# A change to a kernel

A Trainium2 kernel in raw Bass. Each change is traced through the code before it is run; then its result is given, and at the end why.

## The inputs

From the reference program:

~~~python
kernel_name = 'mk_seq_postln_d1_jaxref_r8_41e9c8'
~~~

The reference program's inputs, by name, type and shape:

~~~text
L0_attn_x: float32 [1, 2048, 128]
L0_attn_Wq: float32 [128, 128]
L0_attn_Wk: float32 [128, 128]
L0_attn_Wv: float32 [128, 128]
L0_ffn_wqkv: float32 [2, 128, 1536]
L0_ffn_q_scale: float32 [2, 64]
L0_ffn_k_scale: float32 [2, 64]
L0_ffn_wo: float32 [2, 512, 128]
L0_ffn_ln_g: float32 [2, 128]
L0_ffn_ln_b: float32 [2, 128]
L0_ffn_w1: float32 [2, 128, 682]
L0_ffn_b1: float32 [2, 682]
L0_ffn_w2: float32 [2, 341, 128]
L0_ffn_b2: float32 [2, 128]
~~~

## The kernel

This version passes the check below. Parts that the changes do not touch are left out, as marked.

~~~python
import concourse.bass as bass
from concourse import mybir
from contextlib import ExitStack
import numpy as np
P = 128
N = 2048
TILES = N // P
D = 128
DEPTH = 2
HEADS = 8
DH = 64
PAIRS = HEADS // 2
WINDOW = 64
INNER = HEADS * DH
HID = int(D * 4 * 2 / 3)
CHUNKS = [(c, min(P, HID - c)) for c in range(0, HID, P)]
GROUP = 512
GROUPS = N // GROUP
AHEAD = 5
NEG = -3.0e38
EPS = 1e-5
NORM_BANK = (1, 2, 3, 7)
NORM_PARTS = (slice(0, 2), slice(2, 16))
HALVES = ((0, 64), (64, 128))
def build(nc, x, w_qkv1, rope1, w_qkv, q_scale, k_scale, w_o, ln_g, ln_b, w_1, b_1, w_2, b_2, xpos, out):
    F = mybir.dt.float32
    R = mybir.dt.float32r
    BF = mybir.dt.bfloat16
    ALU = mybir.AluOpType
    ACT = mybir.ActivationFunctionType
    AX = mybir.AxisListType
    ctx = ExitStack()
    with ctx:
        def sb(name, shape, dt=F):
            return ctx.enter_context(nc.sbuf_tensor(name, shape, dt))
        def sem(name):
            return ctx.enter_context(nc.semaphore(name))
        ident = sb("ident", [P, P])
        ident_bf = sb("ident_bf", [P, P], BF)
        centre = sb("centre", [P, P])
        average = sb("average", [P, P])
# ... lines 42 to 55 left out
        x0 = sb("x0", [P, N + 1])
        xa = sb("xa", [P, N + 1])
        xb = sb("xb", [P, N + 1])
# ... lines 59 to 74 left out
        bias = sb("bias", [P, 2])
        rsum = sb("rsum", [P, 2])
        rinv = sb("rinv", [P, 2])
        hs_hi, hs_lo = (sb(f"hs_{n}", [P, 2, P], R) for n in ("hi", "lo"))
        v_tmp = sb("v_tmp", [P, 2, INNER])
        v_dram = nc.dram_tensor("v_dram", (TILES, P, INNER), F, kind="Internal").ap()
# ... lines 81 to 99 left out
        eps = sb("eps", [P, 1])
        hc, rs, hn, sqf = (arena[:, N * a:N * (a + 1)] for a in range(4))
# ... lines 102 to 106 left out
        ps = ctx.enter_context(nc.psum_tensor("ps", [P, 8, 512], F))
# ... lines 108 to 119 left out
        s_ve, s_eps = sem("var_eps"), sem("eps_made")
        s_x0p, s_x0a, s_x0v = sem("x0_in_psum"), sem("x0_saved_by_scalar"), sem("x0_saved_by_vector")
        s_hs, s_hl, s_proj, s_sq, s_qs, s_vsv, s_ks, s_ss = [sem(n) for n in (
            "hs_high_staged", "hs_low_staged", "qkv_in_psum", "squared", "q_saved", "v_saved", "k_saved", "sumsq_made")]
# ... lines 124 to 128 left out
        s_pt, s_pte, s_pv, s_oe, s_y, s_xb = [sem(n) for n in (
            "probs_transposed", "pt_saved", "pv_in_psum", "ot_saved", "attn_y", "xb_made")]
        s_vout = [sem("v_written_0"), sem("v_written_1")]
        s_vst = [sem("v_staged_0"), sem("v_staged_1")]
        s_cp, s_hc, s_sqf, s_vp2, s_ln, s_rs, s_hr, s_hn = [sem(n) for n in (
            "centred_in_psum", "centred_saved", "centred_squared", "var_in_psum", "var_log", "rstd_row", "hn_scaled", "hn_made")]
        s_g, s_a, s_ge, s_gu, s_y2, s_xf = [sem(n) for n in (
            "gate_in_psum", "value_in_psum", "gelu_made", "gated", "ffn_y", "ffn_out")]
# ... lines 137 to 140 left out
        def after(eng, semaphore, value):
            if not isinstance(value, int) or value > 0:
                eng.wait_ge(semaphore, value)
        def tiles_in_pairs(eng, first, loop_from, loop_to, last, step):
            for t in range(first, loop_from):
                step(t, t % 2)
            with eng.Fori(loop_from // 2, loop_to // 2) as pair:
                for u in range(2):
                    step(2 * pair + u, u)
            for t in range(loop_to, last):
                step(t, t % 2)
        def staged(l, t, u):
            layer = 16 * (3 * TILES // 2 - (1 - u))
            return layer * l + 24 * (t - u) + (48 if u else 32)
        def keys1(i):
            return min(P * (i + 1) + 1, N)
        LOTS = []
        ends1 = []
# ... lines 159 to 167 left out
        def lots_of(i):
            return range(ends1[i - 1] if i else 0, ends1[i])
        def await_saved1(eng, lot):
            if lot >= 0:
                _, _, who, count = LOTS[lot]
                eng.wait_ge(s_te1[who], count)
        def save1(eng, copy, lot):
            _, keys, who, _ = LOTS[lot]
            eng.wait_ge(s_t1, lot + 1)
            after(eng, s_pv1, lot - 1)
            if keys is None:
                ins = copy(ptx[0:1, :], ps[0:1, 4 + lot % 2, 0:P])
            else:
                m = P * len(keys)
                ins = copy(ptb[:, lot % 2, 0:m], ps[:, 4 + lot % 2, 0:m])
            ins.then_inc(s_te1[who], 1)
# ... lines 184 to 186 left out
        def _(sp):
# ... lines 188 to 211 left out
            def load_tables():
                for c in range(2):
                    for s in range(2):
                        sp.dma_start(scaled[:, c, s], xpos[c, s].rearrange("(t p) d -> p t d", p=P)).then_inc(s_tab, 16)
            sp.wait_ge(s_x0p, GROUPS)
            load_tables()
            for l in range(DEPTH):
                def write_v(t, u):
                    sp.wait_ge(s_vsv, TILES * l + t + 1)
                    sp.dma_start(v_dram[bass.ds(t, 1)].rearrange("o p n -> p (o n)"), v_tmp[:, u, :]).then_inc(s_vout[u], 16)
# ... lines 222 to 224 left out
                def stage(t, u):
                    T = TILES * l + t
                    after(sp, s_pv, T - 1)
                    sp.dma_start(vs[:, u, :], v_dram[bass.ds(t, 1)].rearrange("o p n -> p (o n)")).then_inc(s_vst[u], 16)
                    sp.dma_start(vm[0:64, u, :], v_dram[bass.ds(t, 1), 0:64].rearrange("o p n -> p (o n)")).then_inc(s_vst[u], 16)
                    if not (isinstance(t, int) and t == 0):
                        sp.dma_start(vm[64:128, u, :], v_dram[bass.ds(t - 1, 1), 64:128].rearrange("o p n -> p (o n)")).then_inc(s_vst[u], 16)
# ... lines 232 to 244 left out
        def _(pool):
            g = nc.gpsimd
            steps = [0]
            def chain(ins):
                steps[0] += 1
                ins.then_inc(s_cchain, 1)
                pool.wait_ge(s_cchain, steps[0])
# ... lines 252 to 254 left out
            chain(g.tensor_copy(ident_bf[:], ident[:]))
            g.memset(x0[0:64, N:N + 1], 0.0).then_inc(s_id, 1)
            pool.wait_ge(s_id, 1)
            chain(g.memset(mask1[:], 0.0))
            chain(g.affine_select(out=mask1[:], in_=mask1[:], compare_op=ALU.is_ge, fill=NEG, base=1,
# ... lines 260 to 275 left out
            for buffer in (xa, xb):
                chain(g.memset(buffer[64:128, 0:1], 0.0))
            g.memset(x0[64:128, 0:1], 0.0).then_inc(s_const, 1)
            pool.wait_ge(s_const, 1)
            splits = [0]
            def split(hi, lo, w, semaphore):
                g.tensor_copy(hi, w).then_inc(s_wsplit, 1)
                splits[0] += 1
                pool.wait_ge(s_wsplit, splits[0])
                g.tensor_tensor(lo, w, hi.bitcast(F), ALU.subtract).then_inc(semaphore, 1)
            def split_wqkv(l):
                pool.wait_ge(s_wqkv, 16 * (l + 1))
                after(pool, s_proj, 3 * TILES * l)
                split(wqkv_hi[:], wqkv_lo[:], wqkv[:], s_wq)
            def split_w12(l):
                pool.wait_ge(s_wrest, 16 * 28)
                after(pool, s_y2, GROUPS * l)
                split(w1_hi[:], w1_lo[:], w1[:, l], s_w12)
                for c, (o, m) in enumerate(CHUNKS):
                    split(w2_hi[0:m, c], w2_lo[0:m, c], w2[0:m, l, c], s_w12)
            split_wqkv(0)
            split_w12(0)
            pool.wait_ge(s_qks, 64)
            for l in range(DEPTH):
                src = xa if l else x0
                if l:
                    pool.wait_ge(s_xf, 2 * GROUPS * l)
                def stage_h(t, u):
                    T = TILES * l + t
                    if l == 0 and isinstance(t, int) and t in (0, 2):
                        pool.wait_ge(s_x0a, 2 * t or 1)
                        pool.wait_ge(s_x0v, 2 * t or 1)
                    after(pool, s_proj, 3 * (T - 1))
                    g.tensor_copy(hs_hi[:, u, :], src[:, bass.ds(P * t, P)]).then_inc(s_hs, 1)
                def scale_tables(t):
                    row = bass.ds(t, 1)
                    cos, sin = (scaled[:, c, :, row, :].rearrange("p s o d -> p s (o d)") for c in range(2))
                    g.tensor_tensor(cos, cos, qkscale[:, l], ALU.mult).then_inc(s_scaled, 1)
                    for h in range(2):
                        o, i = slice(32 * h, 32 * h + 32), slice(32 * (1 - h), 32 * (1 - h) + 32)
                        g.tensor_tensor(sin[:, :, o], sin[:, :, o], qkscale[:, l, :, i], ALU.mult).then_inc(s_scaled, 1)
# ... lines 317 to 320 left out
                tiles_in_pairs(pool, 4, 4, TILES - 4, TILES - 4, stage_h)
                pool.wait_ge(s_tab, 64 * (l + 1))
                for t in range(4):
                    stage_h(TILES - 4 + t, t % 2)
                    if t < 3:
                        scale_tables(t)
                def front(t, T):
                    pool.wait_ge(s_scaled, 3 * T + 3)
                    pool.wait_ge(s_qn, T + 1)
                    after(pool, s_tt, 2 * T)
                    g.tensor_tensor(tc.rearrange("p (s h) d -> p s h d", s=2), qn.rearrange("p (s h) d -> p s h d", s=2),
                                    scaled[:, 0, :, bass.ds(t, 1), :].to_broadcast([P, 2, HEADS, DH]),
                                    ALU.mult).then_inc(s_tc, 1)
# ... lines 334 to 336 left out
                def step(t, u):
                    T = TILES * l + t
                    if not (isinstance(t, int) and t + 2 >= TILES):
                        front(t + 2, T + 2)
                    if not (isinstance(t, int) and t < 0):
                        pool.wait_ge(s_inv, T + 1)
                        after(pool, s_pt, 2 * T)
                        g.tensor_tensor(pr.rearrange("p (b k) -> p b k", b=8), sc[u].rearrange("p (b k) -> p b k", b=8),
                                        sinv[:, :, None].to_broadcast([P, 8, P]), ALU.mult).then_inc(s_pn, 1)
                        if not (isinstance(t, int) and t + AHEAD >= TILES):
                            scale_tables(t + AHEAD)
# ... lines 348 to 352 left out
                for j in range(GROUPS):
                    part = slice(GROUP * j, GROUP * (j + 1))
                    pool.wait_ge(s_nhi, GROUPS * l + j + 1)
                    g.tensor_tensor(hn_lo[:, part], hn[:, part], hn_hi[:, part].bitcast(F), ALU.subtract).then_inc(s_nlo, 1)
            pool.wait_ge(s_nlo, GROUPS * DEPTH)
# ... lines 358 to 365 left out
        def _(pe):
# ... lines 367 to 409 left out
            def transpose1(lot):
                i, keys, _, _ = LOTS[lot]
                await_saved1(pe, lot - 2)
                bank = 4 + lot % 2
                if keys is None:
                    ins = tr(ps[0:1, bank, 0:P], pbuf[:, i % 2, P * (i + 1):P * (i + 1) + 1], ident[:])
                else:
                    for a, k in enumerate(keys):
                        ins = tr(ps[:, bank, P * a:P * (a + 1)], pbuf[:, i % 2, P * k:P * (k + 1)], ident[:])
                ins.then_inc(s_t1, 1)
            def product1(lot):
                i, keys, _, _ = LOTS[lot]
                await_saved1(pe, lot)
                if keys is None:
                    pe.wait_ge(s_vx[(i + 1) // 4], 16)
                    ins = mm(ps[:, 6 + i % 2, 0:P], ptx[0:1, :], vx[0:1, i + 1, :], start=False, stop=True)
                else:
                    for a, k in enumerate(keys):
                        ins = mm(ps[:, 6 + i % 2, 0:P], ptb[:, lot % 2, P * a:P * (a + 1)], v1[:, k, :],
                                 start=k == 0, stop=lot == ends1[i] - 1 and a == len(keys) - 1)
                ins.then_inc(s_pv1, 1)
# ... lines 431 to 462 left out
            for l in range(DEPTH):
                pe.wait_ge(s_wq, l + 1)
                def project(t, u):
                    T = TILES * l + t
                    if l == 0 and isinstance(t, int) and t == 1:
                        pe.wait_ge(s_x0a, 2)
                        pe.wait_ge(s_x0v, 2)
                    pe.wait_ge(s_hs, T + 1)
                    pe.wait_ge(s_hl, T + 1)
                    after(pe, s_vsv, T - 1)
                    after(pe, s_ks, T - 1)
                    for a in range(3):
                        part = slice(INNER * a, INNER * (a + 1))
                        mm(ps[:, 3 * u + a, :], hs_hi[:, u, :], wqkv_hi[:, part], start=True, stop=False)
                        mm(ps[:, 3 * u + a, :], hs_hi[:, u, :], wqkv_lo[:, part], start=False, stop=False)
                        mm(ps[:, 3 * u + a, :], hs_lo[:, u, :], wqkv_hi[:, part], start=False, stop=True).then_inc(s_proj, 1)
# ... lines 479 to 481 left out
                def transposes(t, T, u):
                    pe.wait_ge(s_qr, T + 1)
                    after(pe, s_qev, T)
                    after(pe, s_xb, 2 * (T - 3))
                    for s, bank in ((1, 0), (0, 1)):
                        for g in range(PAIRS):
                            c = INNER * s + P * g
                            ins = tr(ps[:, bank, P * g:P * (g + 1)], qr[:, c:c + P], ident[:])
                        ins.then_inc(s_tt, 1)
# ... lines 491 to 510 left out
                def transpose_probs(t, T):
                    pe.wait_ge(s_pn, T + 1)
                    for b in range(2):
                        for a in range(4):
                            c = 512 * b + P * a
                            ins = tr(ps[:, 4 + b, P * a:P * (a + 1)], pr[:, c:c + P], ident[:])
                        ins.then_inc(s_pt, 1)
                def values(t, T, u):
                    pe.wait_ge(s_vst[u], staged(l, t, u))
                    after(pe, s_oe, 2 * T)
                    for b in range(2):
                        pe.wait_ge(s_pte, 2 * T + b + 1)
                        for a in range(4):
                            g, w = 2 * b + a // 2, a % 2
                            c = 512 * b + P * a
                            ins = mm(ps[:, 6 + b, P * a:P * (a + 1)], (vs if w else vm)[:, u, P * g:P * (g + 1)], pt2[:, c:c + P],
                                     start=True, stop=True)
                    ins.then_inc(s_pv, 1)
                def project_out(t, T, kept):
                    pe.wait_ge(s_kev, kept)
                    pe.wait_ge(s_oe, 2 * T + 2)
                    for g in range(PAIRS):
                        ins = mm(ps[:, 0, 0:P], wo[:, l, g, :], ot[:, g, :], start=g == 0, stop=g == PAIRS - 1)
                    ins.then_inc(s_y, 1)
                def centred(j):
                    pe.wait_ge(s_xb, 2 * (TILES * l + 4 * j + 4))
                    mm(ps[:, NORM_BANK[j], :], centre[:], xb[:, GROUP * j:GROUP * (j + 1)], start=True, stop=True).then_inc(s_cp, 1)
                def variance(j):
                    pe.wait_ge(s_sqf, GROUPS * l + j + 1)
                    mm(ps[:, NORM_BANK[j], :], average[:], sqf[:, GROUP * j:GROUP * (j + 1)], start=True, stop=True).then_inc(s_vp2, 1)
                def step(t, u):
                    T = TILES * l + t
                    exact = isinstance(t, int)
                    ahead = not (exact and t + 1 >= TILES)
                    if not (exact and not 0 <= t < TILES):
                        scores(t, T, u)
                    if not (exact and t < 2):
                        values(t - 2, T - 2, u)
                    if ahead:
                        transposes(t + 1, T + 1, 1 - u)
                    if exact and t == TILES:
                        pe.wait_ge(s_qev, TILES * (l + 1))
                        centred(0)
                    if not (exact and not 1 <= t <= TILES):
                        transpose_probs(t - 1, T - 1)
                    if exact and t == TILES:
                        pe.wait_ge(s_exp, 8 * TILES * (l + 1))
                        centred(1)
                    if exact and t == TILES + 1:
                        for j in range(3):
                            variance(j)
                    if not (exact and t < 2):
                        project_out(t - 2, T - 2, T + 2 if ahead else TILES * (l + 1))
                    if exact and t == TILES:
                        centred(2)
                tiles_in_pairs(pe, -1, 2, TILES - 2, TILES + 2, step)
                centred(3)
                variance(3)
                pe.wait_ge(s_ln, GROUPS * (l + 1))
                def one_pass(o, w, x, start, stop):
                    mm(o, w[0], x[0], start=start, stop=False)
                    mm(o, w[0], x[1], start=False, stop=False)
                    return mm(o, w[1], x[0], start=False, stop=stop)
                def up(j, J):
                    part = slice(GROUP * j, GROUP * (j + 1))
                    h = (hn_hi[:, part], hn_lo[:, part])
                    pe.wait_ge(s_nlo, J + 1)
                    for c, (o, m) in enumerate(CHUNKS):
                        after(pe, s_gu, 3 * (J - 1) + c + 1)
                        for bank, f, semaphore in ((2 * c, HID + o, s_g), (2 * c + 1, o, s_a)):
                            one_pass(ps[0:m, bank, :], (w1_hi[:, f:f + m], w1_lo[:, f:f + m]), h, True, True).then_inc(semaphore, 1)
                def down(j, J):
                    after(pe, s_xf, 2 * J)
                    for c, (o, m) in enumerate(CHUNKS):
                        part = slice(GROUP * c, GROUP * (c + 1))
                        pe.wait_ge(s_glo, 3 * J + c + 1)
                        ins = one_pass(ps[:, 6, :], (w2_hi[0:m, c, :], w2_lo[0:m, c, :]), (gu_hi[0:m, part], gu_lo[0:m, part]),
                                       c == 0, c == len(CHUNKS) - 1)
                    ins.then_inc(s_y2, 1)
                pe.wait_ge(s_w12, 4 * (l + 1))
                def final_transposes(j):
                    if j == GROUPS - 1:
                        pe.wait_ge(s_fs3, 2)
                    else:
                        pe.wait_ge(s_fs, 2 * (j + 1))
                    after(pe, s_fcopy, j)
                    for t in range(4):
                        ins = tr(ps[:, 7, P * t:P * (t + 1)], fin[:, GROUP * j + P * t:GROUP * j + P * (t + 1)], ident[:])
                    ins.then_inc(s_ft, 1)
# ... lines 600 to 611 left out
        def _(act):
            act_fn = nc.scalar.activation
            for j in range(GROUPS):
                act.wait_ge(s_xtp, j + 1)
                act_fn(xt[:, GROUP * j:GROUP * (j + 1)], ps[:, j, :], ACT.Copy).then_inc(s_xt, 1)
            def save_v1(j):
                act.wait_ge(s_vp, j + 1)
                act_fn(v1[:, 4 * j:4 * j + 4, :].rearrange("p t d -> p (t d)"), ps[:, 4, :], ACT.Copy).then_inc(s_v, 1)
# ... lines 620 to 637 left out
            for j in range(GROUPS):
                act.wait_ge(s_x0p, j + 1)
                act_fn(x0[0:64, GROUP * j:GROUP * (j + 1)], ps[0:64, 4 + j, :], ACT.Copy).then_inc(s_x0a, 1)
            for l in range(DEPTH):
                def project(t, u):
                    T = TILES * l + t
                    qk = qk_all[:, bass.ds(t, 1), :, :].rearrange("p o h d -> p (o h d)")
                    act.wait_ge(s_proj, 3 * T + 1)
                    after(act, s_ss, T - 1)
                    act_fn(sq[:, u, 0:INNER], ps[:, 3 * u, :], ACT.Square).then_inc(s_sq, 1)
                    act_fn(qk[:, 0:INNER], ps[:, 3 * u, :], ACT.Copy).then_inc(s_qs, 1)
                    act.wait_ge(s_proj, 3 * T + 3)
                    after(act, s_vout[u], 8 * (T - u))
                    act_fn(v_tmp[:, u, :], ps[:, 3 * u + 2, :],
                           ACT.Copy).then_inc(s_vsv, 1)
                    act.wait_ge(s_ks, T + 1)
                    act_fn(sq[:, u, INNER:2 * INNER], qk[:, INNER:2 * INNER], ACT.Square).then_inc(s_sq, 1)
                def root(n):
                    tiles = NORM_PARTS[n]
                    act.wait_ge(s_nm, 2 * l + n + 1)
                    act_fn(ssm[:, tiles], ssm[:, tiles], ACT.Sqrt).then_inc(s_nq, 1)
                tiles_in_pairs(act, 0, 2, TILES - 2, TILES - 2, project)
                root(0)
# ... lines 661 to 663 left out
                def transposed(t, T, u):
                    act.wait_ge(s_tt, 2 * T + 1)
                    act_fn(kring[:, :, u:u + 3:2, :], ps[:, 0, :].rearrange("p (g a k) -> p g a k", g=PAIRS, a=2),
                           ACT.Copy).then_inc(s_kev, 1)
                    act.wait_ge(s_tt, 2 * T + 2)
                    for h, (a, b) in enumerate(HALVES):
                        ins = act_fn(qbd[a:b, :, :, h, :], ps[a:b, 1, :].rearrange("p (g w q) -> p g w q", g=PAIRS, w=2), ACT.Copy)
                        if h:
                            ins.then_inc(s_qev, 1)
                def exponentials(t, T, u):
                    after(act, s_pn, T - 1)
                    after(act, s_inv, T)
                    for c in range(8):
                        if c % 4 == 0:
                            act.wait_ge(s_mx, 2 * T + c // 4 + 1)
                        act_fn(sc[u][:, P * c:P * (c + 1)], ps[:, 2 + c // 4, P * (c % 4):P * (c % 4 + 1)], ACT.Exp,
                               bias=smax[:, c:c + 1], accum_out=ssum[:, c:c + 1]).then_inc(s_exp, 1)
                def save_pt(t, T, u):
                    after(act, s_pv, T)
                    for b in range(2):
                        act.wait_ge(s_pt, 2 * T + b + 1)
                        act_fn(pt2[:, 512 * b:512 * (b + 1)], ps[:, 4 + b, :], ACT.Copy).then_inc(s_pte, 1)
                def save_centred(j):
                    act.wait_ge(s_cp, GROUPS * l + j + 1)
                    centred = ps[:, NORM_BANK[j], :]
                    act_fn(hc[:, GROUP * j:GROUP * (j + 1)], centred, ACT.Copy).then_inc(s_hc, 1)
                    act_fn(sqf[:, GROUP * j:GROUP * (j + 1)], centred, ACT.Square).then_inc(s_sqf, 1)
                def variance_logs(a, b):
                    act.wait_ge(s_vp2, GROUPS * l + b)
                    for j in range(a, b):
                        act_fn(rs[:, GROUP * j:GROUP * (j + 1)], ps[:, NORM_BANK[j], :], ACT.Ln, bias=eps[:, 0:1]).then_inc(s_ln, 1)
                def step(t, u):
                    T = TILES * l + t
                    exact = isinstance(t, int)
                    if not (exact and not 0 <= t < TILES):
                        exponentials(t, T, u)
                    if not (exact and t + 1 >= TILES):
                        transposed(t + 1, T + 1, 1 - u)
                    if exact and t == TILES:
                        save_centred(0)
                    if not (exact and t < 1):
                        save_pt(t - 1, T - 1, 1 - u)
                    if exact and t == TILES:
                        save_centred(1)
                        save_centred(2)
                tiles_in_pairs(act, -1, 2, TILES - 2, TILES + 1, step)
                def hn_high(j):
                    part = slice(GROUP * j, GROUP * (j + 1))
                    act.wait_ge(s_hn, GROUPS * l + j + 1)
                    act_fn(hn_hi[:, part], hn[:, part], ACT.Copy).then_inc(s_nhi, 1)
                def gelu(J, c):
                    m = CHUNKS[c][1]
                    act.wait_ge(s_g, 3 * J + c + 1)
                    act_fn(ge[0:m, GROUP * c:GROUP * (c + 1)], ps[0:m, 2 * c, :], ACT.Gelu,
                           bias=b1[0:m, l, 1, c:c + 1]).then_inc(s_ge, 1)
                def gated_high(J, c):
                    m, part = CHUNKS[c][1], slice(GROUP * c, GROUP * (c + 1))
                    act.wait_ge(s_gu, 3 * J + c + 1)
                    after(act, s_y2, J)
                    act_fn(gu_hi[0:m, part], gu[0:m, part], ACT.Copy).then_inc(s_ghi, 1)
                def final_copy(j):
                    act.wait_ge(s_ft, j + 1)
                    act_fn(y_out[:, 4 * j:4 * j + 4, :].rearrange("p t d -> p (t d)"), ps[:, 7, :], ACT.Copy).then_inc(s_fcopy, 1)
                variance_logs(0, 3)
                save_centred(3)
                variance_logs(3, 4)
                for j in range(GROUPS):
                    part = slice(GROUP * j, GROUP * (j + 1))
                    act.wait_ge(s_ln, GROUPS * l + j + 1)
                    act_fn(rs[:, part], rs[:, part], ACT.Exp, scale=-0.5).then_inc(s_rs, 1)
                hn_high(0)
                for j in range(GROUPS):
                    J = GROUPS * l + j
                    if j + 1 < GROUPS:
                        hn_high(j + 1)
# ... lines 739 to 746 left out
                if l == DEPTH - 1:
                    final_copy(2)
                    act.wait_ge(s_ve, 3)
                    act_fn(std[:, 0:12], std[:, 0:12], ACT.Sqrt).then_inc(s_sd, 1)
            act.wait_ge(s_ve, 4)
            act_fn(std[:, 12:16], std[:, 12:16], ACT.Sqrt).then_inc(s_sd, 1)
        @block.vector
        def _(dve):
            v = nc.vector
            v.memset(eps[:], EPS).then_inc(s_eps, 1)
            def rope1_chunk(j):
                part = slice(GROUP * j, GROUP * (j + 1))
                dve.wait_ge(s_rope[j], 16)
                for s, dst in enumerate((qt, kt)):
# ... lines 761 to 763 left out
                    for r in range(2):
                        v.tensor_tensor(rope_tmp[:, r, :], ps[:, 4 + 2 * s + r, :], rope[:, r, part],
                                        ALU.mult).then_inc(s_rsn if r else s_rc, 1)
                    dve.wait_ge(s_rc, n + 1)
                    dve.wait_ge(s_rsn, n + 1)
                    v.tensor_tensor(dst[:, part], rope_tmp[:, 0, :], rope_tmp[:, 1, :], ALU.add).then_inc(s_qkt, 1)
            def maximum1(i):
                dve.wait_ge(s_s1, i + 1)
                after(dve, s_e1, i - 1)
                v.tensor_reduce(nmax[:, i % 2:i % 2 + 1], ps[:, 0:4, :].rearrange("p b n -> p (b n)")[:, 0:keys1(i)],
                                AX.X, ALU.max, negate=True).then_inc(s_m1, 1)
                dve.wait_ge(s_m1, i + 1)
                v.tensor_scalar(bias[:, i % 2:i % 2 + 1], nmax[:, i % 2:i % 2 + 1], SCALE1, None, ALU.mult).then_inc(s_b1, 1)
            def residual1(i):
                v.reciprocal(rinv[:, i % 2:i % 2 + 1], rsum[:, i % 2:i % 2 + 1]).then_inc(s_ri1, 1)
                dve.wait_ge(s_ri1, i + 1)
                dve.wait_ge(s_pv1, ends1[i])
                v.scalar_tensor_tensor(x_tok[:, i, :], ps[:, 6 + i % 2, 0:P], rinv[:, i % 2:i % 2 + 1], x_tok[:, i, :],
                                       ALU.mult, ALU.add).then_inc(s_o1, 1)
                dve.wait_ge(s_o1, i + 1)
                v.bn_stats(stats[:, i, :], x_tok[:, i, :]).then_inc(s_bs, 1)
                dve.wait_ge(s_bs, i + 1)
                v.bn_aggr(mean_var[:, i, :], stats[:, i, :]).then_inc(s_ba, 1)
            def inverse_std(n, tiles):
                var_eps(n, tiles)
                invert_std(n, tiles)
            def var_eps(n, tiles):
                dve.wait_ge(s_ba, TILES * (n // 2) + tiles.stop)
                v.tensor_scalar(std[:, tiles], mean_var[:, tiles, 1], EPS, None, ALU.add).then_inc(s_ve, 1)
            def invert_std(n, tiles):
                dve.wait_ge(s_sd, n + 1)
                v.reciprocal(rstd[:, tiles], std[:, tiles]).then_inc(s_rd, 1)
                dve.wait_ge(s_rd, n + 1)
            def normalise1(t):
                v.tensor_scalar(x_tok[:, t, :], x_tok[:, t, :], mean_var[:, t, 0:1], rstd[:, t:t + 1],
                                ALU.subtract, ALU.mult).then_inc(s_ln1, 1)
            def save_x0(j):
                dve.wait_ge(s_x0p, j + 1)
                v.tensor_copy(x0[64:128, GROUP * j + 1:GROUP * (j + 1) + 1], ps[64:128, 4 + j, :]).then_inc(s_x0v, 1)
            for j in range(2):
                rope1_chunk(j)
# ... lines 805 to 832 left out
            def final_tile(t):
                return ps[:, 7, P * (t % 4):P * (t % 4 + 1)] if t >= 12 else y_out[:, t, :]
            def final_stats(j):
                if j == 3:
                    dve.wait_ge(s_ft, j + 1)
                else:
                    dve.wait_ge(s_fcopy, j + 1)
                for t in range(4 * j, 4 * j + 4):
                    v.bn_stats(stats[:, t, :], final_tile(t)).then_inc(s_bs, 1)
                for t in range(4 * j, 4 * j + 4):
                    dve.wait_ge(s_bs, TILES + t + 1)
                    v.bn_aggr(mean_var[:, t, :], stats[:, t, :]).then_inc(s_ba, 1)
            def final_norm(t):
                v.tensor_scalar(y_out[:, t, :], final_tile(t), mean_var[:, t, 0:1], rstd[:, t:t + 1],
                                ALU.subtract, ALU.mult).then_inc(s_fo, 1)
            for l in range(DEPTH):
                src = xa if l else x0
                def stage_low(t, u):
                    T = TILES * l + t
                    if l == 0 and isinstance(t, int) and t == 2:
                        dve.wait_ge(s_x0a, GROUPS)
                        dve.wait_ge(s_x0v, GROUPS)
                    dve.wait_ge(s_hs, T + 1)
                    after(dve, s_proj, 3 * (T - 1))
                    v.tensor_tensor(hs_lo[:, u, :], src[:, bass.ds(P * t, P)], hs_hi[:, u, :].bitcast(F), ALU.subtract).then_inc(s_hl, 1)
                def project(t, u):
                    T = TILES * l + t
                    if not (isinstance(t, int) and t + 1 >= TILES):
                        stage_low(t + 1, 1 - u)
                    dve.wait_ge(s_proj, 3 * T + 2)
                    v.tensor_copy(qk_all[:, bass.ds(t, 1), HEADS:2 * HEADS, :].rearrange("p o h d -> p (o h d)"),
                                  ps[:, 3 * u + 1, :]).then_inc(s_ks, 1)
                    if not (isinstance(t, int) and t == 0):
                        sum_squares(t - 1, 1 - u)
                def sum_squares(t, u):
                    T = TILES * l + t
                    dve.wait_ge(s_sq, 2 * T + 2)
                    v.tensor_reduce(ss[:, bass.ds(t, 1), :].rearrange("p o h -> p (o h)"), sq[:, u, :].rearrange("p (h d) -> p h d", d=DH),
                                    AX.X, ALU.add).then_inc(s_ss, 1)
                if l:
                    dve.wait_ge(s_xf, 2 * GROUPS * l)
                else:
                    dve.wait_ge(s_x0a, 1)
                stage_low(0, 0)
                def clip(n):
                    tiles = NORM_PARTS[n]
                    dve.wait_ge(s_ss, TILES * l + tiles.stop)
                    v.tensor_scalar(ssm[:, tiles], ss[:, tiles], 1e-24, None, ALU.max).then_inc(s_nm, 1)
                def invert_norm(n):
                    tiles = NORM_PARTS[n]
                    dve.wait_ge(s_nq, 2 * l + n + 1)
                    v.reciprocal(rn[:, tiles], ssm[:, tiles]).then_inc(s_nr, 1)
                    dve.wait_ge(s_nr, 2 * l + n + 1)
                tiles_in_pairs(dve, 0, 2, TILES - 2, TILES - 2, project)
                clip(0)
                project(TILES - 2, 0)
                invert_norm(0)
                project(TILES - 1, 1)
                def normalise(t, T):
                    after(dve, s_tc, T)
                    after(dve, s_ts, 2 * T)
                    v.tensor_tensor(qn, qk_all[:, bass.ds(t, 1), :, :].rearrange("p o h d -> p (o h) d"),
                                    rn[:, bass.ds(t, 1), :].rearrange("p o h -> p (o h)")[:, :, None].to_broadcast([P, 2 * HEADS, DH]),
                                    ALU.mult).then_inc(s_qn, 1)
                def times_sin(t, T):
                    dve.wait_ge(s_scaled, 3 * T + 3)
                    dve.wait_ge(s_qn, T + 1)
                    after(dve, s_qr, T)
                    qh, th = (z.rearrange("p (s h) d -> p s h d", s=2) for z in (qn, ts))
                    for h in range(2):
                        o, i = slice(32 * h, 32 * h + 32), slice(32 * (1 - h), 32 * (1 - h) + 32)
                        v.tensor_tensor(th[:, :, :, o], qh[:, :, :, i],
                                        scaled[:, 1, :, bass.ds(t, 1), o].to_broadcast([P, 2, HEADS, 32]),
                                        ALU.mult).then_inc(s_ts, 1)
                def rotate(t, T):
                    dve.wait_ge(s_ts, 2 * T + 2)
                    dve.wait_ge(s_tc, T + 1)
                    v.tensor_tensor(qr, tc.rearrange("p h d -> p (h d)"), ts.rearrange("p h d -> p (h d)"), ALU.add).then_inc(s_qr, 1)
                def maximum(t, T, u):
                    for b in range(2):
                        dve.wait_ge(s_s, 2 * T + b + 1)
                        v.tensor_reduce(smax[:, 4 * b:4 * b + 4], ps[:, 2 + b, :].rearrange("p (c k) -> p c k", c=4),
                                        AX.X, ALU.max, negate=True).then_inc(s_mx, 1)
                def invert_sums(t, T, u):
                    dve.wait_ge(s_exp, 8 * T + 8)
                    after(dve, s_pn, T)
                    v.reciprocal(sinv[:], ssum[:]).then_inc(s_inv, 1)
                def save_out(t, T, u):
                    dve.wait_ge(s_pv, T + 1)
                    after(dve, s_y, T)
                    for h, (a, b) in enumerate(HALVES):
                        o = ps[a:b, 6:8, :].rearrange("p b (g w h q) -> p (b g w) h q", g=2, w=2, h=2)
                        v.tensor_copy(ot[a:b].rearrange("p g (w q) -> p (g w) q", w=2), o[:, :, h, :]).then_inc(s_oe, 1)
                def residual(t, T):
                    dve.wait_ge(s_y, T + 1)
                    for h, (a, b) in enumerate(HALVES):
                        c = bass.ds(P * t + h, P)
                        v.tensor_tensor(xb[a:b, c], ps[a:b, 0, 0:P], src[a:b, c], ALU.add).then_inc(s_xb, 1)
                def step(t, u):
                    T = TILES * l + t
                    exact = isinstance(t, int)
                    ahead = not (exact and t + 2 >= TILES)
                    now = not (exact and not 0 <= t < TILES)
                    behind = not (exact and t < 2)
                    if now:
                        maximum(t, T, u)
                    if ahead:
                        normalise(t + 2, T + 2)
                    if behind:
                        save_out(t - 2, T - 2, u)
                    if ahead:
                        times_sin(t + 2, T + 2)
                    if now:
                        invert_sums(t, T, u)
                    if behind:
                        residual(t - 2, T - 2)
                    if ahead:
                        rotate(t + 2, T + 2)
                T = TILES * l
                normalise(0, T)
                sum_squares(TILES - 1, 1)
                clip(1)
                times_sin(0, T)
                rotate(0, T)
                normalise(1, T + 1)
                invert_norm(1)
                times_sin(1, T + 1)
                rotate(1, T + 1)
                tiles_in_pairs(dve, 0, 2, TILES - 2, TILES + 2, step)
                dve.wait_ge(s_wrest, 16 * 28)
                for j in range(GROUPS):
                    J = GROUPS * l + j
                    part = slice(GROUP * j, GROUP * (j + 1))
                    dve.wait_ge(s_hc, J + 1)
                    dve.wait_ge(s_rs, J + 1)
                    v.tensor_tensor(hn[:, part], hc[:, part], rs[:, part], ALU.mult).then_inc(s_hr, 1)
                    dve.wait_ge(s_hr, J + 1)
                    v.tensor_scalar(hn[:, part], hn[:, part], cols[:, l, 0:1], cols[:, l, 1:2], ALU.mult, ALU.add).then_inc(s_hn, 1)
                def gate(J, c):
                    m, part = CHUNKS[c][1], slice(GROUP * c, GROUP * (c + 1))
                    dve.wait_ge(s_a, 3 * J + c + 1)
                    dve.wait_ge(s_ge, 3 * J + c + 1)
                    after(dve, s_ghi, 3 * (J - 1) + c + 1)
                    after(dve, s_glo, 3 * (J - 1) + c + 1)
                    v.scalar_tensor_tensor(gu[0:m, part], ps[0:m, 2 * c + 1, :], b1[0:m, l, 0, c:c + 1],
                                           ge[0:m, part], ALU.add, ALU.mult).then_inc(s_gu, 1)
                def gated_low(J):
                    after(dve, s_y2, J)
                    for c, (o, m) in enumerate(CHUNKS):
                        part = slice(GROUP * c, GROUP * (c + 1))
                        dve.wait_ge(s_ghi, 3 * J + c + 1)
                        v.tensor_tensor(gu_lo[0:m, part], gu[0:m, part], gu_hi[0:m, part].bitcast(F), ALU.subtract).then_inc(s_glo, 1)
                def residual2(j, J):
                    dve.wait_ge(s_y2, J + 1)
                    for h, (a, b) in enumerate(HALVES):
                        part = slice(GROUP * j + h, GROUP * (j + 1) + h)
                        v.scalar_tensor_tensor(xa[a:b, part], ps[a:b, 6, :], cols[a:b, l, 2:3], xb[a:b, part],
                                               ALU.add, ALU.add).then_inc(s_xf, 1)
                for j in range(GROUPS):
                    J = GROUPS * l + j
# ... lines 993 to 1000 left out
                    gated_low(J)
                    if l == DEPTH - 1 and j >= 2:
                        final_stats(j - 2)
                if l == DEPTH - 1:
                    final_stats(2)
                    inverse_std(2, slice(0, 12))
                    for t in range(12):
                        final_norm(t)
                residual2(GROUPS - 1, GROUPS * (l + 1) - 1)
            dve.wait_ge(s_xf, 2 * GROUPS * DEPTH)
            for h, (a, b) in enumerate(HALVES):
                part = slice(GROUP * 3 + h, GROUP * 4 + h)
                v.tensor_tensor(fin[a:b, GROUP * 3:GROUP * 4], xa[a:b, part], x0[a:b, part], ALU.add).then_inc(s_fs3, 1)
            final_stats(3)
            inverse_std(3, slice(12, 16))
            for t in range(12, 16):
                final_norm(t)
def rope_constants():
    i = np.arange(D // 2, dtype=np.float32)
    theta = np.power(np.float32(10000.0), (np.float32(-2.0) * i / np.float32(D)).astype(np.float32)).astype(np.float32)
    angle = np.arange(N, dtype=np.float32)[:, None] * theta[None, :]
    cos, sin = np.cos(angle).astype(np.float32), np.sin(angle).astype(np.float32)
    sign = np.where(np.arange(D) % 2 == 0, -1.0, 1.0).astype(np.float32)
    return np.ascontiguousarray(np.stack([np.repeat(cos, 2, 1).T, (np.repeat(sin, 2, 1) * sign).T]))
# ... lines 1025 to 1033 left out
    both = lambda a: np.concatenate([a, a], -1).astype(f)
# ... lines 1035 to 1038 left out
def kernel(L0_attn_x, L0_attn_Wq, L0_attn_Wk, L0_attn_Wv, L0_ffn_wqkv, L0_ffn_q_scale, L0_ffn_k_scale, L0_ffn_wo,
# ... lines 1040 to 1054 left out
    for name, a in arrays.items():
        a = np.ascontiguousarray(np.asarray(a))
        feeds[f"in_{name}"] = a
        args.append(nc.dram_tensor(f"in_{name}", a.shape, mybir.dt.from_np(a.dtype), kind="ExternalInput").ap())
    out = nc.dram_tensor("out", (1, N, D), mybir.dt.float32, kind="ExternalOutput").ap()
# ... lines 1060 to 1063 left out
~~~

## The check

Each version is built for the chip and then run in the instruction-level simulator with its race detector on. The run must end, and the outputs must be finite and agree with the reference within bounds. A version can fail by a data race, a semaphore race, a deadlock, NaN or inf, wrong values, a read of memory that it has not written, or a refusal by the build. The simulator fills memory that was never written with NaN and refuses most reads of bytes that still belong to an earlier tile.

## Change 1, to the kernel above

~~~diff
--- before.py
+++ after.py
@@ -19,7 +19,7 @@
 AHEAD = 5
 NEG = -3.0e38
 EPS = 1e-5
-NORM_BANK = (1, 2, 3, 7)
+NORM_PARTS2 = ((1, 0, 4), (2, 4, 8), (3, 8, 12), (4, 12, 15), (4, 15, 16))
 NORM_PARTS = (slice(0, 2), slice(2, 16))
 HALVES = ((0, 64), (64, 128))
 def build(nc, x, w_qkv1, rope1, w_qkv, q_scale, k_scale, w_o, ln_g, ln_b, w_1, b_1, w_2, b_2, xpos, out):
@@ -149,6 +149,9 @@
                     step(2 * pair + u, u)
             for t in range(loop_to, last):
                 step(t, t % 2)
+        def norm_part(n):
+            bank, a, b = NORM_PARTS2[n]
+            return ps[:, bank, P * (a % 4):P * (a % 4) + P * (b - a)]
         def staged(l, t, u):
             layer = 16 * (3 * TILES // 2 - (1 - u))
             return layer * l + 24 * (t - u) + (48 if u else 32)
@@ -298,13 +301,13 @@
             pool.wait_ge(s_qks, 64)
             for l in range(DEPTH):
                 src = xa if l else x0
-                if l:
-                    pool.wait_ge(s_xf, 2 * GROUPS * l)
                 def stage_h(t, u):
                     T = TILES * l + t
                     if l == 0 and isinstance(t, int) and t in (0, 2):
                         pool.wait_ge(s_x0a, 2 * t or 1)
                         pool.wait_ge(s_x0v, 2 * t or 1)
+                    if l and isinstance(t, int) and t in (0, 2):
+                        pool.wait_ge(s_xf, 2 * (GROUPS * (l - 1) + (2 * t or 1)))
                     after(pool, s_proj, 3 * (T - 1))
                     g.tensor_copy(hs_hi[:, u, :], src[:, bass.ds(P * t, P)]).then_inc(s_hs, 1)
                 def scale_tables(t):
@@ -532,12 +535,15 @@
                     for g in range(PAIRS):
                         ins = mm(ps[:, 0, 0:P], wo[:, l, g, :], ot[:, g, :], start=g == 0, stop=g == PAIRS - 1)
                     ins.then_inc(s_y, 1)
-                def centred(j):
-                    pe.wait_ge(s_xb, 2 * (TILES * l + 4 * j + 4))
-                    mm(ps[:, NORM_BANK[j], :], centre[:], xb[:, GROUP * j:GROUP * (j + 1)], start=True, stop=True).then_inc(s_cp, 1)
-                def variance(j):
-                    pe.wait_ge(s_sqf, GROUPS * l + j + 1)
-                    mm(ps[:, NORM_BANK[j], :], average[:], sqf[:, GROUP * j:GROUP * (j + 1)], start=True, stop=True).then_inc(s_vp2, 1)
+                def centred(n):
+                    _, a, b = NORM_PARTS2[n]
+                    pe.wait_ge(s_xb, 2 * (TILES * l + b))
+                    mm(norm_part(n), centre[:], xb[:, P * a:P * b], start=True, stop=True).then_inc(s_cp, 1)
+                def variance(n):
+                    _, a, b = NORM_PARTS2[n]
+                    pe.wait_ge(s_sqf, len(NORM_PARTS2) * l + n + 1)
+                    pe.wait_ge(s_hc, len(NORM_PARTS2) * l + n + 1)
+                    mm(norm_part(n), average[:], sqf[:, P * a:P * b], start=True, stop=True).then_inc(s_vp2, 1)
                 def step(t, u):
                     T = TILES * l + t
                     exact = isinstance(t, int)
@@ -557,15 +563,19 @@
                         pe.wait_ge(s_exp, 8 * TILES * (l + 1))
                         centred(1)
                     if exact and t == TILES + 1:
-                        for j in range(3):
-                            variance(j)
+                        variance(0)
+                        variance(1)
                     if not (exact and t < 2):
                         project_out(t - 2, T - 2, T + 2 if ahead else TILES * (l + 1))
+                    if exact and t == TILES + 1:
+                        variance(2)
+                        centred(3)
                     if exact and t == TILES:
                         centred(2)
                 tiles_in_pairs(pe, -1, 2, TILES - 2, TILES + 2, step)
-                centred(3)
+                centred(4)
                 variance(3)
+                variance(4)
                 pe.wait_ge(s_ln, GROUPS * (l + 1))
                 def one_pass(o, w, x, start, stop):
                     mm(o, w[0], x[0], start=start, stop=False)
@@ -683,15 +693,15 @@
                     for b in range(2):
                         act.wait_ge(s_pt, 2 * T + b + 1)
                         act_fn(pt2[:, 512 * b:512 * (b + 1)], ps[:, 4 + b, :], ACT.Copy).then_inc(s_pte, 1)
-                def save_centred(j):
-                    act.wait_ge(s_cp, GROUPS * l + j + 1)
-                    centred = ps[:, NORM_BANK[j], :]
-                    act_fn(hc[:, GROUP * j:GROUP * (j + 1)], centred, ACT.Copy).then_inc(s_hc, 1)
-                    act_fn(sqf[:, GROUP * j:GROUP * (j + 1)], centred, ACT.Square).then_inc(s_sqf, 1)
-                def variance_logs(a, b):
-                    act.wait_ge(s_vp2, GROUPS * l + b)
-                    for j in range(a, b):
-                        act_fn(rs[:, GROUP * j:GROUP * (j + 1)], ps[:, NORM_BANK[j], :], ACT.Ln, bias=eps[:, 0:1]).then_inc(s_ln, 1)
+                def save_centred(n):
+                    _, a, b = NORM_PARTS2[n]
+                    act.wait_ge(s_cp, len(NORM_PARTS2) * l + n + 1)
+                    act_fn(sqf[:, P * a:P * b], norm_part(n), ACT.Square).then_inc(s_sqf, 1)
+                    act_fn(hc[:, P * a:P * b], norm_part(n), ACT.Copy).then_inc(s_hc, 1)
+                def variance_log(j):
+                    bank, a, _ = NORM_PARTS2[j]
+                    act.wait_ge(s_vp2, len(NORM_PARTS2) * l + (j + 1 if j < 3 else 5))
+                    act_fn(rs[:, GROUP * j:GROUP * (j + 1)], ps[:, bank, :], ACT.Ln, bias=eps[:, 0:1]).then_inc(s_ln, 1)
                 def step(t, u):
                     T = TILES * l + t
                     exact = isinstance(t, int)
@@ -724,9 +734,11 @@
                 def final_copy(j):
                     act.wait_ge(s_ft, j + 1)
                     act_fn(y_out[:, 4 * j:4 * j + 4, :].rearrange("p t d -> p (t d)"), ps[:, 7, :], ACT.Copy).then_inc(s_fcopy, 1)
-                variance_logs(0, 3)
+                for j in range(3):
+                    variance_log(j)
                 save_centred(3)
-                variance_logs(3, 4)
+                save_centred(4)
+                variance_log(3)
                 for j in range(GROUPS):
                     part = slice(GROUP * j, GROUP * (j + 1))
                     act.wait_ge(s_ln, GROUPS * l + j + 1)
@@ -845,20 +857,23 @@
             def final_norm(t):
                 v.tensor_scalar(y_out[:, t, :], final_tile(t), mean_var[:, t, 0:1], rstd[:, t:t + 1],
                                 ALU.subtract, ALU.mult).then_inc(s_fo, 1)
+            def stage_low(l, t, u):
+                T = TILES * l + t
+                src = xa if l else x0
+                if l == 0 and isinstance(t, int) and t == 2:
+                    dve.wait_ge(s_x0a, GROUPS)
+                    dve.wait_ge(s_x0v, GROUPS)
+                dve.wait_ge(s_hs, T + 1)
+                after(dve, s_proj, 3 * (T - 1))
+                v.tensor_tensor(hs_lo[:, u, :], src[:, bass.ds(P * t, P)], hs_hi[:, u, :].bitcast(F), ALU.subtract).then_inc(s_hl, 1)
             for l in range(DEPTH):
                 src = xa if l else x0
-                def stage_low(t, u):
-                    T = TILES * l + t
-                    if l == 0 and isinstance(t, int) and t == 2:
-                        dve.wait_ge(s_x0a, GROUPS)
-                        dve.wait_ge(s_x0v, GROUPS)
-                    dve.wait_ge(s_hs, T + 1)
-                    after(dve, s_proj, 3 * (T - 1))
-                    v.tensor_tensor(hs_lo[:, u, :], src[:, bass.ds(P * t, P)], hs_hi[:, u, :].bitcast(F), ALU.subtract).then_inc(s_hl, 1)
                 def project(t, u):
                     T = TILES * l + t
-                    if not (isinstance(t, int) and t + 1 >= TILES):
-                        stage_low(t + 1, 1 - u)
+                    if l and isinstance(t, int) and t == 1:
+                        dve.wait_ge(s_xf, 2 * GROUPS * l)
+                    if not (isinstance(t, int) and t + 1 >= TILES) and not (l and isinstance(t, int) and t == 0):
+                        stage_low(l, t + 1, 1 - u)
                     dve.wait_ge(s_proj, 3 * T + 2)
                     v.tensor_copy(qk_all[:, bass.ds(t, 1), HEADS:2 * HEADS, :].rearrange("p o h d -> p (o h d)"),
                                   ps[:, 3 * u + 1, :]).then_inc(s_ks, 1)
@@ -869,11 +884,10 @@
                     dve.wait_ge(s_sq, 2 * T + 2)
                     v.tensor_reduce(ss[:, bass.ds(t, 1), :].rearrange("p o h -> p (o h)"), sq[:, u, :].rearrange("p (h d) -> p h d", d=DH),
                                     AX.X, ALU.add).then_inc(s_ss, 1)
-                if l:
-                    dve.wait_ge(s_xf, 2 * GROUPS * l)
-                else:
+                if l == 0:
                     dve.wait_ge(s_x0a, 1)
-                stage_low(0, 0)
+                    dve.wait_ge(s_x0v, 1)
+                    stage_low(0, 0, 0)
                 def clip(n):
                     tiles = NORM_PARTS[n]
                     dve.wait_ge(s_ss, TILES * l + tiles.stop)
@@ -887,7 +901,6 @@
                 clip(0)
                 project(TILES - 2, 0)
                 invert_norm(0)
-                project(TILES - 1, 1)
                 def normalise(t, T):
                     after(dve, s_tc, T)
                     after(dve, s_ts, 2 * T)
@@ -950,10 +963,11 @@
                         rotate(t + 2, T + 2)
                 T = TILES * l
                 normalise(0, T)
+                project(TILES - 1, 1)
+                times_sin(0, T)
                 sum_squares(TILES - 1, 1)
+                rotate(0, T)
                 clip(1)
-                times_sin(0, T)
-                rotate(0, T)
                 normalise(1, T + 1)
                 invert_norm(1)
                 times_sin(1, T + 1)
@@ -963,7 +977,7 @@
                 for j in range(GROUPS):
                     J = GROUPS * l + j
                     part = slice(GROUP * j, GROUP * (j + 1))
-                    dve.wait_ge(s_hc, J + 1)
+                    dve.wait_ge(s_hc, len(NORM_PARTS2) * l + (j + 1 if j < 3 else 5))
                     dve.wait_ge(s_rs, J + 1)
                     v.tensor_tensor(hn[:, part], hc[:, part], rs[:, part], ALU.mult).then_inc(s_hr, 1)
                     dve.wait_ge(s_hr, J + 1)
@@ -1004,15 +1018,22 @@
                 if l == DEPTH - 1:
                     final_stats(2)
                     inverse_std(2, slice(0, 12))
-                    for t in range(12):
-                        final_norm(t)
+                else:
+                    dve.wait_ge(s_xf, 2 * (GROUPS * l + 1))
+                    for t in range(2):
+                        stage_low(l + 1, t, t)
                 residual2(GROUPS - 1, GROUPS * (l + 1) - 1)
             dve.wait_ge(s_xf, 2 * GROUPS * DEPTH)
             for h, (a, b) in enumerate(HALVES):
                 part = slice(GROUP * 3 + h, GROUP * 4 + h)
                 v.tensor_tensor(fin[a:b, GROUP * 3:GROUP * 4], xa[a:b, part], x0[a:b, part], ALU.add).then_inc(s_fs3, 1)
+            for t in range(4):
+                final_norm(t)
             final_stats(3)
-            inverse_std(3, slice(12, 16))
+            var_eps(3, slice(12, 16))
+            for t in range(4, 12):
+                final_norm(t)
+            invert_std(3, slice(12, 16))
             for t in range(12, 16):
                 final_norm(t)
 def rope_constants():
~~~

### Trace

1. Hunks in order.
- `NORM_BANK` is replaced by `NORM_PARTS2`: parts 0–2 in banks 1, 2, 3; parts 3 and 4 both in bank 4 (tiles 12–14 and tile 15).
- `norm_part(n)`: part 3 is `ps[:, 4, 0:384]`, part 4 is `ps[:, 4, 384:512]`.
- GpSimd: the `s_xf` wait moves into `stage_h`.
- TensorE: `centred` and `variance` work per part, with a new `s_hc` wait, in a new order.
- ScalarE: Square before Copy in `save_centred`; `variance_log`; new tail order.
- VectorE: `stage_low` hoisted; `project` guards; `project(TILES - 1, 1)` moved; new `s_hc` count; early `stage_low(l + 1, t, t)`; `final_norm` reordered.

2. Bank 4, TensorE order. Layer 0, t = 17: `variance(0)`, `variance(1)`, `project_out(15)`, `variance(2)`, `centred(3)`; after the loop `centred(4)`, `variance(3)`, `variance(4)`.
Is the earlier use of bank 4 finished before `centred(3)`? `values(15)` at t = 17 waits `s_pte >= 31` and `32`, which are the copies of banks 4 and 5 in `save_pt(15)`. That wait frees the bank.
`centred(3)` waits `s_xb >= 30` (residual of tile 14) and raises `s_cp` to 4. `centred(4)` waits only `s_xb >= 32`, then writes `ps[:, 4, 384:512]` on all 128 partitions.

3. Bank 4, ScalarE order. After the loop: `variance_log(0..2)`, `save_centred(3)`, `save_centred(4)`, `variance_log(3)`.
`save_centred(3)` waits `s_cp >= 4` and reads `ps[:, 4, 0:384]` twice, Square then Copy.
Does anything order these reads against the matmul of `centred(4)`? That matmul follows `s_xb >= 32`, from VectorE's `residual(15)`, which follows `s_y >= 16` from `project_out(15)`, which follows `s_kev` and `s_oe`. Earlier on TensorE, `variance(2)` waited `s_sqf >= 3` and `s_hc >= 3`, which cover parts 0–2 only. No wait on `s_sqf >= 4` or `s_hc >= 4` stands before `centred(4)`. In the other direction, `save_centred(3)` needs `s_cp >= 4`, not 5.
So a TensorE write to bank 4, columns 384–511, and ScalarE reads of bank 4, columns 0–383, are unordered on the same partitions. The bytes are disjoint, the bank is one.

4. A second pair in the same bank. `variance(3)` waits `s_sqf >= 4` and `s_hc >= 4`, then writes `ps[:, 4, 0:384]`. Those two increments come from `save_centred(3)`. ScalarE's next work is `save_centred(4)`, which waits `s_cp >= 5`; `centred(4)` precedes `variance(3)` on TensorE, and matmuls complete in program order. Both engines are thus released by the same event: the end of `save_centred(3)`. ScalarE reads `ps[:, 4, 384:512]` twice while TensorE writes columns 0–383. Nothing makes `variance(3)` wait for count 5, and `save_centred(4)` does not wait on `s_vp2`.
The Trainium skill, "PSUM — Partial Sum Buffer", states that a TensorE write and a ScalarE read on one bank and quadrant collide even at disjoint columns, that the hardware does not arbitrate, and that PSUM must be guarded by bank rather than by address. In the passing version each part had its own bank (1, 2, 3, 7). Both pairs are bank conflicts, missing an ordering edge on every schedule, in layer 0 already.

5. Rest of the norm counts. `variance(4)` waits `s_sqf >= 5`, `s_hc >= 5`; `variance_log(3)` waits `s_vp2 >= 5` and reads all of bank 4, by then fully written. All matmuls here have `start=True, stop=True`, so cleared written-bits cost no data. `s_ln` still rises 4 per layer, matching `GROUPS * (l + 1)`, and that wait guards the reuse of bank 4 by `up`. For j = 3 VectorE waits `s_hc >= 5l + 5`, covering columns 1536–2047 of `hc`. `variance(0)` needs `save_centred(0)` from ScalarE's step 16, which needs `centred(0)` from TensorE's step 16: no cycle. Bank 3 for `centred(2)` keeps its earlier place after the `s_exp` wait.
`centred(3)` reads `xb[:, 1536:1920]`. The upper half is shifted by one column, so column 1536 there comes from tile 11 and column 1919 from tile 14, both within `s_xb >= 30`. `residual(15)` writes from 1920 or 1921 upward, outside that range.

6. GpSimd `stage_h` in layer 1. t = 0 waits `s_xf >= 2 * (0 + 1) = 2`, group 0 of `xa`: columns 0–511 (lower), 1–512 (upper, column 0 from the memset). Tiles 0 and 1 read columns 0–255, inside that. t = 2 waits `2 * (0 + 4) = 8`, all groups. The calls for t < 4 are in left-out lines 317–320. `after(pool, s_proj, 3 * (T - 1))` for T = 16 is 45 and guards `hs_hi` slot 0, last read by T = 14. GpSimd reaches layer 1 only after its `hn_lo` loop, whose `s_nhi` counts come from `hn_high(j + 1)`, none of which depends on the last `residual2`.

7. VectorE early staging. In layer 0 it waits `s_xf >= 2`, then `stage_low(1, 0, 0)` and `stage_low(1, 1, 1)` wait `s_hs >= 17`, `18` and `s_proj >= 45`, `48`. These are met in layer 0 or by step 6 without `residual2(3)`. In layer 1 `project(0)` skips staging, `project(1)` waits `s_xf >= 8` and stages t = 2. `s_hl` keeps one increment per tile in order.

8. TensorE can now start layer 1's `project(0)` and `project(1)` before `residual2(3)`. They write banks 0–5; `residual2` reads bank 6. Were banks 0–5 released? `down(3)` waited `s_glo >= 12`, which follows `s_gu` and `s_ge` for all chunks, so gelu and gate reads are done. The place of `split_wqkv(1)` and the order of `up`/`down` calls are left out.

9. Moved `project(15)`. `normalise(0)` now precedes it and reads `qk_all` tile 0 and `rn`, behind `s_nr`. GpSimd's `front(0)` waits `s_qn` and blocks nothing that `project(15)` needs, since `stage_h(15)` comes earlier in its stream. `times_sin(0)` waits `s_scaled >= 3`, produced beside `stage_h(12)`. TensorE's `transposes(0)` writes banks 0 and 1 after `rotate(0)`, which still follows `sum_squares(15)` and `s_sq >= 32`, as well as the bank-4 copy in `project(15)`. `clip(1)` waits `s_ss >= 16`. The chain has no cycle on the printed lines.

10. Final part. `final_norm(0..11)` uses `rstd` behind `s_rd >= 3` in `inverse_std(2, ...)`. `s_fo` still rises in tile order 0 to 15. `var_eps(3)` waits `s_ba >= 32` and `invert_std(3)` waits `s_sd >= 4`, given by ScalarE after `s_ve >= 4`. `final_transposes(3)` waits `s_fs3` and `s_fcopy`, neither delayed by the move.

11. Weighing. No new operand type, engine or memory appears, so the build should accept the kernel. Counts and wait chains close in steps 5–10. What stays open is bank 4 at the end of layer 0's attention: first `centred(4)` against `save_centred(3)`, then `variance(3)` against `save_centred(4)`. The missing edge holds on every schedule, and the check counts a PSUM bank conflict as a data race. The forecast is a failure by that conflict.

Verdict before the run: it fails with a data race (chance of passing: 17 in 100).

### Result

The version failed with a data race.

~~~text
PsumBankConflict: PSUM bank conflict (core 0): Activation READ(ps) and the earlier PE WRITE(ps) both use PSUM bank 4, partitions 0-31, and nothing orders them: the earlier instruction is PE instruction #1200 and engine Activation is only synchronized with PE instructions through #1199.
Prior Instruction I-2089 :  PE Matmult wait:S[xb_made]>=32 out=[dt.float32@ps_set+2432:[[4096, 128], [1, 128]]] in=[dt.float32@xb_set+1920:[[2049, 128], [1, 128]], dt.float32@centre_set:[[128, 128], [1, 128]]] start_tensor_calc=True stop_tensor_calc=True tile_size=(128, 128) tile_position=(0, 0)  update:S[centred_in_psum]++1
Current Instruction I-3335 : ACT Activation wait:S[centred_in_psum]>=4 out=[dt.float32@qk_all_set+7680:[[16384, 128], [1, 384]]] in=[dt.float32@ps_set+2048:[[4096, 128], [1, 384]], 0, 1, 0] func=ActivationFunctionType.Square  update:S[centred_squared]++1
~~~

## Trying a fix

Step 3: `centred(4)` (`S[xb_made]>=32`, offset 2432 = bank 4, column 384) against the Square of `save_centred(3)` (`S[centred_in_psum]>=4`, offset 2048). Its bank choice must be split, also for step 4: part 4 centred in bank 7, its variance in bank 4.

~~~diff
--- before.py
+++ after.py
@@ -20,5 +20,5 @@
 NEG = -3.0e38
 EPS = 1e-5
-NORM_PARTS2 = ((1, 0, 4), (2, 4, 8), (3, 8, 12), (4, 12, 15), (4, 15, 16))
+NORM_PARTS2 = ((1, 0, 4), (2, 4, 8), (3, 8, 12), (4, 12, 15), (7, 15, 16))
 NORM_PARTS = (slice(0, 2), slice(2, 16))
 HALVES = ((0, 64), (64, 128))
@@ -150,6 +150,7 @@
             for t in range(loop_to, last):
                 step(t, t % 2)
-        def norm_part(n):
-            bank, a, b = NORM_PARTS2[n]
+        def norm_part(n, home=None):
+            _, a, b = NORM_PARTS2[n]
+            bank = NORM_PARTS2[n if home is None else home][0]
             return ps[:, bank, P * (a % 4):P * (a % 4) + P * (b - a)]
         def staged(l, t, u):
@@ -544,5 +545,5 @@
                     pe.wait_ge(s_sqf, len(NORM_PARTS2) * l + n + 1)
                     pe.wait_ge(s_hc, len(NORM_PARTS2) * l + n + 1)
-                    mm(norm_part(n), average[:], sqf[:, P * a:P * b], start=True, stop=True).then_inc(s_vp2, 1)
+                    mm(norm_part(n, min(n, 3)), average[:], sqf[:, P * a:P * b], start=True, stop=True).then_inc(s_vp2, 1)
                 def step(t, u):
                     T = TILES * l + t
~~~

`centred(4)` and `save_centred(4)` now meet only in bank 7, whose `save_out(15)` reads precede `s_oe >= 32`. Bank 4 takes `variance(3)` after `s_hc >= 4`, and `variance_log(3)` waits for both variance writes. No count changes. The remaining risk is a hidden fault in the moved `project(15)` or the early staging, where aliases of `qn` and `ts` lie in left-out lines. A pass is more likely than not. Chance of passing: 80 in 100.

The patched version passed the check.

The run confirms the patch in the simulator, in both layers; it was not run on a chip. It cures the fault: `centred(4)` and `save_centred(4)` share bank 7, and `variance(3)` finds bank 4 already read. It adds no wait and gives up no overlap or part of the change, only one more bank. The forecast's "aliases of `qn` and `ts`" guesses at left-out lines. The moves of `project(15)` and of staging were not tested alone.

## Why change 1 failed

The rule is in the message and in the Trainium skill, "PSUM — Partial Sum Buffer": accesses of two engines to one bank and quadrant must be ordered, even at disjoint columns. In the original kernel `NORM_BANK` gave each group its own bank, so no matmul of one group could meet ScalarE's reads of another. On a chip an overlap in time raises a collision error and can corrupt the read (not run).

The trace in hindsight. Steps 3 and 4 decided it, and both hold. The second pair, of step 4, was not reported, since the run stopped first; the patched version lacks it too, as `save_centred(4)` there reads bank 7. Steps 6, 8 and 9 rested partly on left-out lines (the `stage_h` calls for t < 4, the `up`/`down` order, the start of GpSimd's `front`); the patched version keeps those changes and passes, which settles them for the simulator only.

To carry over. When a change splits a PSUM result into parts that TensorE writes while another engine reads an earlier part, list the bank of each part. Accesses of two engines to one bank and quadrant, reads against reads included, need an order, as by semaphore waits, direct or through other instructions, or else separate banks or quadrants, even where their columns are disjoint.
